# A change to a kernel

A Trainium2 kernel in raw Bass. Each change is traced through the code before it is run; then its result is given, and at the end why.

## The inputs

From the reference program:

~~~python
kernel_name = 'mk_adj_resnorm_d1_adj_r2_4e70a7'
_drawn_inputs = setup_inputs
def setup_inputs(seed: int=0):
    np.random.seed(seed)
    _w = jnp.asarray
    def _rec_inputs():
        import jax
        import jax.numpy as jnp
        _gk = jax.random.key(seed)
        x = -9.806e-05 + 1 * jax.random.normal(jax.random.fold_in(_gk, 1), (8192, 128), jnp.float32)
        _a = jax.random.bernoulli(jax.random.fold_in(_gk, 2), 0.00195312, (8192, 8192))
        _a = jnp.logical_or(_a, jnp.eye(8192, dtype=bool))
        _af = _a.astype(jnp.float32)
        _af = _af * jax.random.uniform(jax.random.fold_in(_gk, 3), (8192, 8192), jnp.float32, 0.05, 1)
        adj = _af
        return (x, adj)
    x, adj = _rec_inputs()
    def _L0_gnn_setup():
        import jax, jax.numpy as jnp
        import numpy as np
        def _lap_mul(A, x):
            d = 1.0 / jnp.sqrt(jnp.sum(A, axis=-1))
            return d[:, None] * (A @ (d[:, None] * x))
        key = jax.random.key(seed)
        k1, k2, k3, k4, k5, k6 = jax.random.split(key, 6)
        N, D_IN, D_OUT = (2048, 128, 128)
        x = jax.random.normal(k1, (N, D_IN), dtype=jnp.float32)
        A = jax.random.uniform(k2, (N, N), dtype=jnp.float32)
        s1 = 1.0 / np.sqrt(D_IN)
        W1 = jax.random.uniform(k3, (D_IN, D_OUT), minval=-s1, maxval=s1, dtype=jnp.float32)
        b1 = jax.random.uniform(k4, (D_OUT,), minval=-s1, maxval=s1, dtype=jnp.float32)
        W2 = jax.random.uniform(k5, (D_IN, D_OUT), minval=-s1, maxval=s1, dtype=jnp.float32)
        b2 = jax.random.uniform(k6, (D_OUT,), minval=-s1, maxval=s1, dtype=jnp.float32)
        return {'x': x, 'A': A, 'W1': W1, 'b1': b1, 'W2': W2, 'b2': b2, 'sigma': 1, 'k': 4}
    _L0_gnn_all = _L0_gnn_setup()
    _L0_gnn_in = {k: v for k, v in _L0_gnn_all.items() if k in ('W1', 'b1', 'W2', 'b2')}
    del _L0_gnn_all
    return {'x': x, 'adj': adj, 'L0_gnn_W1': _L0_gnn_in['W1'], 'L0_gnn_b1': _L0_gnn_in['b1'], 'L0_gnn_W2': _L0_gnn_in['W2'], 'L0_gnn_b2': _L0_gnn_in['b2']}
def setup_inputs(seed=0):
    import zlib
    import numpy as np
    out = dict(_drawn_inputs(seed))
    spreads = {}
    factors = {}
    for name, (base, spread) in spreads.items():
        noise = np.random.default_rng([zlib.crc32(name.encode()), seed]).standard_normal(out[name].shape)
        drawn = base * np.exp(spread * noise) if base else spread * noise
        out[name] = jnp.asarray(drawn.astype(out[name].dtype))
    for name, factor in factors.items():
        out[name] = (out[name] * factor).astype(out[name].dtype)
    return out
~~~

## The kernel

This version passes the check below. Parts that the changes do not touch are left out, as marked.

~~~python
from contextlib import ExitStack
import concourse.bass as bass
from concourse import mybir
F32 = mybir.dt.float32
F32R = mybir.dt.float32r
BF16 = mybir.dt.bfloat16
U32 = mybir.dt.uint32
I32 = mybir.dt.int32
ALU = mybir.AluOpType
ACT = mybir.ActivationFunctionType
AX_X = mybir.AxisListType.X
P = 128
BLK = 512
TPB = BLK // P
GT = 8
KNN = 4
TOP = 8
KEEP = 3
BANKS1 = 6
LAG = 2
EPS_D2 = 1e-10
EPS_LN = 1e-5
ds = bass.ds
def gnn_resnorm(nc, x, xT, adjb, W1, b1, W2, b2, out):
    N, D = x.shape
    NT = N // P
    NB = N // BLK
    NG = NT // GT
    BPG = GT // TPB
    IBS = NB // GT
    QW = 2048
    NQ = N // QW
    HW = 2 * BLK
    NH = N // HW
    NC = NQ * TOP
# ... lines 36 to 42 stand in the diff
        return [(r + KEEP + 1 + k) % NB for k in range(NB)]
    kept_slots = [STREAM + sum(e + 1 for e in range(1, d)) for d in range(1, KEEP + 2)]
    SLOTS1 = kept_slots[KEEP]
    def slot1(r, k):
        if k < PER_ROW:
            use, slot = divmod(r * PER_ROW + k, STREAM)
        else:
            d = k - PER_ROW + 1
            use, at = divmod(r, d + 1)
# ... lines 52 to 68 left out
    for r, jb in pass1:
# ... lines 70 to 78 left out
    with whole:
# ... lines 80 to 82 left out
        def sem(name):
            return whole.enter_context(nc.semaphore(name))
        def psum(name, shape):
            return whole.enter_context(nc.psum_tensor(name, shape, F32))
        sb = maker(whole)
        aggT = sb("aggT", [P, N])
        y1 = sb("y1", [P, NT * D])
        w1 = sb("w1", [P, D])
        w2 = sb("w2", [P, D])
        b1b = sb("b1b", [P, D])
        ident = sb("ident", [P, P])
        ones = sb("ones", [P, P])
        half = sb("half", [P, GT * KNN])
        neghalf = sb("neghalf", [P, GT])
        iota_c = sb("iota_c", [P, NC])
        quarter_at = sb("quarter_at", [P, NC])
        rs_all = sb("rs_all", [P, NT])
        d1_all = sb("d1_all", [P, NT])
        d2_all = sb("d2_all", [P, NT])
        sq_all = sb("sq_all", [P, NT])
        s_all = sb("s_all", [P, NT * KNN])
        nb_all = sb("nb_all", [P, NT * KNN], U32)
# ... lines 105 to 114 stand in the diff
        agg_zeroed = sem("agg_zeroed")
        loaded = [sem(f"loaded{k}") for k in range(SLOTS1)]
        rows_added = sem("rows_added")
# ... lines 118 to 126 left out
        p2_rows = sem("p2_rows")
        usum_ready = sem("usum_ready")
        z_ready = sem("z_ready")
        zstep = sem("zstep")
        z_done = sem("z_done")
# ... lines 132 to 139 stand in the diff
        gram_free = sem("gram_free")
        gram_ready = sem("gram_ready")
        quarter_ready = sem("quarter_ready")
        quarter_keyed = sem("quarter_keyed")
        quarter_free = sem("quarter_free")
        knn_step = sem("knn_step")
        grp_step = sem("grp_step")
        v_ready = sem("v_ready")
# ... lines 148 to 153 stand in the diff
        xg_loaded = sem("xg_loaded")
        xtg_loaded = sem("xtg_loaded")
        psx_ready = sem("psx_ready")
        yw_done = sem("yw_done")
        yw_stored = sem("yw_stored")
        a_loaded = [sem(f"a_loaded{k}") for k in range(IBS * BPG)]
        block_used = sem("block_used")
        prod_ready = sem("prod_ready")
        prod_free = sem("prod_free")
# ... lines 163 to 167 left out
        ofin_ready = sem("ofin_ready")
        fin_ready = sem("fin_ready")
        fin_step = sem("fin_step")
# ... lines 171 to 180 left out
        acc = s1("acc", [P, WB])
        scope.close()
        right = ExitStack()
# ... lines 184 to 202 stand in the diff
        xw_g = s3("xw_g", [P, GT * D])
        stat_h = s3("stat_h", [P, 2, P], F32R)
        stat_l = s3("stat_l", [P, 2, P], F32R)
        cand = s3("cand", [P, 2, NC])
        cand_at = s3("cand_at", [P, GT, NC], U32)
        cand_f = cand_at[:].bitcast(F32)
        pick = s3("pick", [P, GT, NC])
        topv = s3("topv", [P, GT, TOP])
        top_at = s3("top_at", [P, GT, TOP], U32)
        top_f = s3("top_f", [P, GT, KNN])
        nb_f = s3("nb_f", [P, GT, KNN])
# ... lines 214 to 220 stand in the diff
        right.close()
        right = ExitStack()
        sr = maker(right)
        gsum = y1
        rows4 = sr("rows4", [P, 2, 4 * KNN, D], F32, "right")
        idx_c = sr("idx_c", [P, 2, 4 * KNN], U32, "right")
        s_c = sr("s_c", [P, 2, 4 * KNN], F32, "right")
        ofin = sr("ofin", [P, 2, IBS, BLK], F32, "right")
        xb = sr("xb", [P, 2, GT, D], F32, "right")
        res = sr("res", [P, GT, D], F32, "right")
# ... lines 231 to 238 left out
        a_tail = sr("a_tail", [P, IBS * BPG, WB], F32, "right")
# ... lines 240 to 242 left out
        def apart(eng):
            eng.sem_inc(wait_carrier, 1)
# ... lines 245 to 249 left out
        def _(sp):
# ... lines 251 to 259 left out
            for r in range(NB):
                for k, jb in enumerate(columns(r)):
# ... lines 262 to 264 left out
                    sp.dma_start(ring1[:, slot, :], adjb[r, jb]).then_inc(loaded[slot], 16)
                    if r == 0 and k == 0:
                        sp.dma_start(y1[:].rearrange("p (t f) -> p t f", f=D), x_t).then_inc(consts_loaded, 16)
            for m, (ib, jb) in enumerate(pass2):
                if m < R2:
                    slot_free(m, uses1(m))
                else:
                    was_ib, was_jb = pass2[m - R2]
                    if was_jb == NB - 1:
                        sp.wait_ge(p2_rows, was_ib + 1)
                    else:
                        sp.wait_ge(p2_blocks, m - R2 + 1 - was_ib)
                sp.dma_start(ring2[:, m % R2, :], adjb[ib, jb]).then_inc(loaded[m % R2], 16)
            def load_a(g, q, ring, slots):
                s = g * GT + q
                for i in range(IBS * BPG):
                    c, b = divmod(i, BPG)
                    if slots[i] == i and len(set(slots)) == 3:
                        if i == 0:
                            sp.wait_ge(prod_ready, s * IBS + IBS)
                    elif slots[i] != i:
                        sp.wait_ge(block_used, s * IBS + 1)
                    elif b == 0:
                        sp.wait_ge(block_used, s * IBS + c - 1)
                    else:
                        sp.wait_ge(prod_ready, s * IBS + c + 1)
                    sp.dma_start(ring[:, slots[i], :], adjb[q * IBS + c, g * BPG + b]).then_inc(a_loaded[i], 16)
            sp.wait_ge(p2_rows, LONE)
# ... lines 293 to 296 left out
            sp.wait_ge(gram_ready, NH * NT)
            sp.wait_ge(quarter_keyed, NQ * NT)
# ... lines 299 to 302 left out
        def _(pool):
            n = [0]
            def made(ins):
                n[0] += 1
                ins.then_inc(pool_consts, 1)
# ... lines 308 to 320 left out
            with pool.Fori(0, NB) as ib:
                pool.wait_ge(rs_ready, ib + 1)
                pool.tensor_tensor(d1_c[:], rs_c[:], neghalf[:, 0:TPB], ALU.pow).then_inc(d1_ready, 1)
            pool.wait_ge(usum_ready, NB)
            pool.memset(aggT[:], 0.0).then_inc(agg_zeroed, 1)
            def add_squares(t):
                for q in range(NQ):
                    pool.wait_ge(quarter_ready, t * NQ + q + 2)
                    pool.tensor_tensor(keys[:, q, :], keys[:, q, :], sqb[:, q * QW:(q + 1) * QW], ALU.add
                                       ).then_inc(quarter_keyed, 1)
            def store_table(g):
# ... lines 332 to 374 stand in the diff
            pool.wait_ge(yw_stored, 16 * NG)
            with pool.Fori(0, (NT // 4) // 2) as half_s:
                s = half_s * 2
                for par in range(2):
                    pool.wait_ge(gsum_done, s + par + 1)
                    pool.tensor_copy(idx_c[:, par, :], nb_all[:, ds((s + par) * (4 * KNN), 4 * KNN)]
# ... lines 381 to 388 left out
        @block.scalar
        def _(act):
            for count in (gram_free, quarter_ready, ycur_ready):
# ... lines 392 to 398 stand in the diff
                act.activation(rs_c[:], ps_rs[:, 0:TPB], ACT.Copy).then_inc(rs_ready, 1)
                act.activation(rs_all[:, ds(ib * TPB, TPB)], ps_rs[:, 0:TPB], ACT.Copy)
                act.wait_ge(d1_ready, ib + 1)
                for k in range(TPB):
                    ys = y1[:, ds(ib * WB // TPB + k * D, D)]
                    act.activation(ys, ys, ACT.Copy, scale=d1_c[:, k:k + 1])
                act.activation(d1_all[:, ds(ib * TPB, TPB)], d1_c[:], ACT.Copy).then_inc(y1_ready, 1)
            with act.Fori(0, KEEP + 1) as ib:
                row1(ib)
            with act.Fori(0, LONE // BANKS1) as six:
                for k in range(BANKS1):
                    saved = six * BANKS1 + k
                    act.wait_ge(p1_rows, saved + 1)
                    act.activation(aggT[:, ds(saved * BLK, BLK)], banks1[k], ACT.Copy).then_inc(agg_saved, 1)
# ... lines 413 to 425 stand in the diff
                ins.then_inc(stat_ready, 1)
            def scores(t, par, last=False):
                for h in range(NH):
                    act.wait_ge(gram_ready, t * NH + h + 1)
                    q = h // 2
                    if h % 2 == 0:
                        act.wait_ge(quarter_free, t * NQ + q + 1)
                    ins = act.activation(keys[:, q, (h % 2) * HW:(h % 2 + 1) * HW],
                                         gb[:, 2 * (h % 2):2 * (h % 2) + 2, :].rearrange("p a b -> p (a b)"),
                                         ACT.Copy)
                    ins.then_inc(gram_free, 1) if h % 2 == 0 else ins.then_inc(quarter_ready, 1)
                    if h == 0 and not last:
                        stationary(t + 1, 1 - par)
            def load_group(g):
                if not isinstance(g, int) or g > 0:
                    act.wait_ge(yw_stored, 16 * g)
                act.dma_start(xw_g[:], xT[:, ds(g * (GT * P), GT * P)]).then_inc(xtg_loaded, 16)
            def load_x(g):
                act.dma_start(ystage[:], x_t[:, ds(g * GT, GT), :]).then_inc(xg_loaded, 16)
            def exp_group(g):
                act.wait_ge(r_ready, g + 1)
                if not isinstance(g, int) or g > 0:
                    act.wait_ge(ystage_ready, g)
                act.activation(s_g[:].rearrange("p a b -> p (a b)"), r_g[:].rearrange("p a b -> p (a b)"),
                               ACT.Exp, scale=-0.5).then_inc(s_ready, 1)
            def next_rows(g, more=True):
                act.wait_ge(ystage_ready, g + 1)
                act.wait_ge(prod_ready, (g * GT + 1) * IBS)
                act.activation(ycur[:], ystage[:].rearrange("p t f -> p (t f)"), ACT.Copy).then_inc(ycur_ready, 1)
                act.wait_ge(ycur_ready, g + 2)
                if more:
                    load_x(g + 1)
            def group(g, product, first=False, last=False):
                if product:
# ... lines 460 to 468 stand in the diff
                with act.Fori(0, pairs // 2) as half_k:
                    k = half_k * 2
                    scores(g * GT + 2 + k, 0)
                    scores(g * GT + 3 + k, 1)
                if last:
# ... lines 474 to 484 stand in the diff
            with act.Fori(LAG, NG - 1) as g:
# ... lines 486 to 493 stand in the diff
            act.wait_ge(gram_ready, NH * NT)
            act.wait_ge(pool_consts, CONSTS + 1)
            def finish(q, par, more):
# ... lines 497 to 499 left out
                act.dma_start(out_t[:, ds(q * GT, GT), :], y_out[:, par]).then_inc(y_stored[par], 16)
# ... lines 501 to 505 left out
            with act.Fori(0, (GT - 2) // 2) as half_q:
                q = half_q * 2
# ... lines 508 to 512 left out
                act.wait_ge(y_stored[par], 16 * (GT // 2 + 1))
        @block.tensor
        def _(pe):
# ... lines 516 to 522 stand in the diff
                    pe.wait_ge(rows_added, (NB - 1) * (r + 1))
                    if r >= 1:
                        pe.wait_ge(y1_ready, r)
                    for it in range(TPB):
                        for jt in range(TPB):
                            mm = pe.matmul(ps_rs[:, it:it + 1], acc[:, jt * BLK + it * P:jt * BLK + (it + 1) * P],
                                           ones[:, 0:1], start=(jt == 0), stop=(jt == TPB - 1))
                    mm.then_inc(rowsum_ready, 1)
                    continue
                slot, use = slot1(r, columns(r).index(jb))
# ... lines 533 to 535 left out
                if jb >= r:
                    pe.wait_ge(y1_ready, jb + 1)
                for jt in range(TPB):
                    mm = pe.matmul(banks1[r % BANKS1], y1[:, (jb * TPB + jt) * D:(jb * TPB + jt + 1) * D],
# ... lines 540 to 542 left out
                mm.then_inc(p1_rows if done1[r, jb][0] else p1_blocks, 1)
            def z_product(r):
# ... lines 545 to 547 left out
                for it in range(TPB):
                    mm = pe.matmul(ps_z[:, it * D:(it + 1) * D], usum[:, it * P:(it + 1) * P], w1[:],
                                   start=True, stop=True)
                mm.then_inc(z_ready, 1)
            def z_transpose(r):
                pe.wait_ge(z_done, r + 1)
                if r >= 1:
                    pe.wait_ge(zl_done, r)
# ... lines 556 to 569 stand in the diff
                if first and ib >= 1:
# ... lines 571 to 577 stand in the diff
                for z_step, v in z_after.get((ib, jb), ()):
# ... lines 579 to 601 stand in the diff
                        pe.matmul(bank, stat_h[:, par, :], zTh[:, cols], start=True, stop=False)
# ... lines 603 to 675 stand in the diff
            dve.sem_inc(yw_done, 1)
            for r in range(NB):
                before, _ = slot1(r, 0)
                for k in range(1, NB):
# ... lines 680 to 687 left out
                    dve.tensor_tensor(acc[:], ring1[:, before, :] if k == 1 else acc[:], ring1[:, slot, :],
                                      ALU.add).then_inc(rows_added, 1)
            dve.wait_ge(p1_rows, NB)
            dve.wait_ge(consts_loaded, 4 * 16)
            def finish_z(v, ib):
                at = 7 * v
                dve.tensor_copy(d1_z[:], d1_all[:, ds(ib * TPB, TPB)]).then_inc(zstep, 1)
# ... lines 695 to 697 left out
                for it in range(TPB):
                    dve.scalar_tensor_tensor(out=z_c[:, it, :], in0=ps_z[:, it * D:(it + 1) * D],
                                             scalar=d1_z[:, it:it + 1], in1=b1b[:], op0=ALU.mult,
                                             op1=ALU.add).then_inc(zstep, 1)
# ... lines 702 to 706 left out
                for it in range(TPB):
                    ins = dve.tensor_tensor_reduce(out=junk[:, it, :], in0=z_c[:, it, :], in1=z_c[:, it, :],
                                                   scale=1.0, scalar=0.0, op0=ALU.mult, op1=ALU.add,
                                                   accum_out=sq_c[:, it:it + 1])
                ins.then_inc(zstep, 1)
                dve.wait_ge(zstep, at + 7)
                dve.tensor_copy(sq_all[:, ds(ib * TPB, TPB)], sq_c[:]).then_inc(z_done, 1)
                dve.wait_ge(zh_done, v + 1)
                cols = ds(ib * BLK, BLK)
                dve.tensor_tensor(zTl[:, cols], ps_zt, zTh[:, cols].bitcast(F32),
                                  ALU.subtract).then_inc(zl_done, 1)
            for ib in range(LONE, NB):
                v = ib - LONE
                dve.wait_ge(z_ready, v + 1)
                dve.tensor_copy(usum[:], banks1[ib % BANKS1]).then_inc(usum_ready, 1)
                finish_z(v, ib)
            dve.wait_ge(agg_saved, LONE)
            with dve.Fori(0, LONE // 2) as half_two:
                for par in range(2):
# ... lines 726 to 747 stand in the diff
                    dve.wait_ge(quarter_keyed, (g * GT + k) * NQ + q + 1)
                    c8 = cand[:, k % 2, q * TOP:(q + 1) * TOP]
                    apart(dve)
# ... lines 751 to 753 left out
                    dve.max_index(cand_at[:, k, q * TOP:(q + 1) * TOP], c8, keys[:, q, :]
                                  ).then_inc(quarter_free, 1)
                dve.max(topv[:, k, :], cand[:, k % 2, :]).then_inc(knn_step, 1)
# ... lines 757 to 767 stand in the diff
                    dve.wait_ge(r_ready, g)
                dve.wait_ge(knn_step, (g * GT + GT) * (NQ + 1))
                sq = sq_all[:, ds(g * GT, GT)].unsqueeze(2).to_broadcast([P, GT, KNN])
                dve.scalar_tensor_tensor(out=v_g[:], in0=topv[:, :, 0:KNN], scalar=-2.0, in1=sq,
                                         op0=ALU.mult, op1=ALU.add).then_inc(grp_step, 1)
                dve.wait_ge(grp_step, at + 1)
                dve.tensor_scalar(v_g[:], v_g[:], 0.0, EPS_D2, ALU.max, ALU.add).then_inc(v_ready, 1)
# ... lines 775 to 777 left out
                dve.tensor_tensor(cand_f, cand_f, quarter_at[:].unsqueeze(1).to_broadcast([P, GT, NC]),
                                  ALU.add).then_inc(grp_step, 1)
                dve.wait_ge(grp_step, at + 4)
                for k in range(KNN):
# ... lines 782 to 787 left out
                    dve.tensor_tensor(pick[:], pick[:], cand_f, ALU.mult).then_inc(grp_step, 1)
                    dve.wait_ge(grp_step, at + 6 + 3 * k)
                    dve.tensor_reduce(nb_f[:, :, k], pick[:], AX_X, ALU.add).then_inc(grp_step, 1)
# ... lines 791 to 820 stand in the diff
                dve.tensor_copy(s_c[:, par, :], s_all[:, ds(s * (4 * KNN), 4 * KNN)]).then_inc(scal_ready, 1)
                dve.wait_ge(scal_ready, s + 1)
                dve.wait_ge(gathered[par], (s - par) * (4 * KNN * 8) + 16 * 4 * KNN)
                for k in range(KNN):
                    if k:
                        dve.wait_ge(gs_step, s * 3 + k)
                    for i in range(4):
                        to = gsum[:, ds(s * (4 * D) + i * D, D)]
                        j = i * KNN + k
                        if k == 0:
                            ins = dve.tensor_scalar(to, rows4[:, par, j, :], s_c[:, par, j:j + 1], None, ALU.mult)
                        else:
                            ins = dve.scalar_tensor_tensor(out=to, in0=rows4[:, par, j, :],
# ... lines 834 to 860 stand in the diff
                dve.wait_ge(gsum_done, 2 * q + 4)
                if not isinstance(q, int) or q > 0:
# ... lines 863 to 869 stand in the diff
                    dve.wait_ge(b2_loaded, 16)
# ... lines 871 to 877 stand in the diff
                                                   in1=xb[:, par, i, :], op0=ALU.mult, op1=ALU.add)
                ins.then_inc(norm_step, 1)
                dve.wait_ge(norm_step, at + 3)
                for i in range(GT):
                    ins = dve.bn_stats(stats[:, i, :], res[:, i, :])
                ins.then_inc(norm_step, 1)
                dve.wait_ge(norm_step, at + 4)
                apart(dve)
                for i in range(GT):
                    ins = dve.bn_aggr(mv[:, i, :], stats[:, i, :])
                ins.then_inc(var_ready, 1)
# ... lines 889 to 892 left out
                for i in range(GT):
                    ins = dve.tensor_scalar(y_out[:, par, i, :], res[:, i, :], mv[:, i, 0:1], rstd[:, i:i + 1],
                                            ALU.subtract, ALU.mult)
                ins.then_inc(y_ready, 1)
# ... lines 897 to 929 left out
~~~

## The check

Each version is built for the chip and then run in the instruction-level simulator with its race detector on. The run must end, and the outputs must be finite and agree with the reference within bounds. A version can fail by a data race, a semaphore race, a deadlock, NaN or inf, wrong values, a read of memory that it has not written, or a refusal by the build. The simulator fills memory that was never written with NaN and refuses most reads of bytes that still belong to an earlier tile.

## Change 1, to the kernel above

~~~diff
--- before.py
+++ after.py
@@ -36,7 +36,7 @@
     STREAM = 7
     PER_ROW = NB - KEEP
     LONE = NB - 1 - KEEP
-    R2 = 6
+    R2 = 4
     WB = TPB * BLK
     assert D == P and IBS == 2 and NB == 16 and NG > LAG + 1 and LONE % BANKS1 == 0
     def columns(r):
@@ -105,10 +105,10 @@
         rs_c = sb("rs_c", [P, TPB])
         d1_c = sb("d1_c", [P, TPB])
         gb = psum("gb", [P, 4, BLK])
-        pp = psum("pp", [P, 2, BLK])
-        px = psum("px", [P, 2, BLK])
+        pp = psum("pp", [P, 2, IBS, BLK])
+        px = pp[:, 1]
         ps_rs, ps_z, ps_zt = (gb[:, k, :] for k in range(3))
-        banks1 = [px[:, 0, :], px[:, 1, :], gb[:, 3, :], pp[:, 1, :], gb[:, 1, :], gb[:, 2, :]]
+        banks1 = [px[:, 0, :], px[:, 1, :], gb[:, 3, :], pp[:, 0, 1, :], gb[:, 1, :], gb[:, 2, :]]
         consts_loaded = sem("consts_loaded")
         pool_consts = sem("pool_consts")
         wait_carrier = sem("wait_carrier")
@@ -132,8 +132,7 @@
         zt_ready = sem("zt_ready")
         zh_done = sem("zh_done")
         zl_done = sem("zl_done")
-        sq_step = sem("sq_step")
-        diag_ready = sem("diag_ready")
+        zsq_ready = sem("zsq_ready")
         sqb_ready = sem("sqb_ready")
         sqb_done = sem("sqb_done")
         stat_ready = sem("stat_ready")
@@ -148,6 +147,7 @@
         r_ready = sem("r_ready")
         s_ready = sem("s_ready")
         pool_step = sem("pool_step")
+        d2_ready = sem("d2_ready")
         ystage_ready = sem("ystage_ready")
         ycur_ready = sem("ycur_ready")
         nb_ready = sem("nb_ready")
@@ -184,19 +184,20 @@
         sr = maker(right)
         zTh = sr("zTh", [P, N], F32R, "right")
         zTl = sr("zTl", [P, N], F32R, "right")
+        sqb = sr("sqb", [P, N], F32, "right")
         scope = ExitStack()
         s2 = maker(scope)
         ring2 = s2("ring2", [P, R2, WB])
         usum = s2("usum", [P, BLK])
         z_c = s2("z_c", [P, TPB, D])
         junk = s2("junk", [P, TPB, D])
+        zsq = s2("zsq", [P, BLK])
         d1_z = s2("d1_z", [P, TPB])
         sq_c = s2("sq_c", [P, TPB])
         scope.close()
         scope = ExitStack()
         s3 = maker(scope)
         keys = y1[:, :].rearrange("p (s w) -> p s w", w=QW)
-        sqb = sr("sqb", [P, N], F32, "right")
         a_ring = s3("a_ring", [P, 3, WB])
         ycur = s3("ycur", [P, GT * D])
         ystage = s3("ystage", [P, GT, D])
@@ -214,7 +215,6 @@
         v_g = s3("v_g", [P, GT, KNN])
         r_g = s3("r_g", [P, GT, KNN])
         s_g = s3("s_g", [P, GT, KNN])
-        sq_c4 = s3("sq_c4", [P, 2, TPB])
         sum_a = s3("sum_a", [P, GT])
         sum_b = s3("sum_b", [P, GT])
         d2_g = s3("d2_g", [P, GT])
@@ -332,43 +332,51 @@
                 pool.wait_ge(yw_done, g + 2)
                 pool.dma_start(yw_t[:, ds(g * GT, GT), :], xw_g[:].rearrange("p (t f) -> p t f", f=D)
                                ).then_inc(yw_stored, 16)
-            def weights(g):
+            def distance_root(g):
                 pool.wait_ge(v_ready, g + 1)
                 pool.tensor_tensor(r_g[:].rearrange("p a b -> p (a b)"), v_g[:].rearrange("p a b -> p (a b)"),
                                    half[:], ALU.pow).then_inc(r_ready, 1)
+            def row_weights(g):
                 pool.wait_ge(s_ready, g + 1)
                 pool.tensor_copy(s_all[:, ds(g * (GT * KNN), GT * KNN)], s_g[:].rearrange("p a b -> p (a b)"))
                 pool.tensor_tensor(sum_a[:], s_g[:, :, 0], s_g[:, :, 1], ALU.add).then_inc(pool_step, 1)
                 pool.tensor_tensor(sum_b[:], s_g[:, :, 2], s_g[:, :, 3], ALU.add).then_inc(pool_step, 1)
-                pool.wait_ge(pool_step, 5 * g + 2)
+                pool.wait_ge(pool_step, 4 * g + 2)
                 pool.tensor_tensor(sum_a[:], sum_a[:], sum_b[:], ALU.add).then_inc(pool_step, 1)
-                pool.wait_ge(pool_step, 5 * g + 3)
+                pool.wait_ge(pool_step, 4 * g + 3)
                 pool.tensor_tensor(sum_b[:], sum_a[:], rs_all[:, ds(g * GT, GT)], ALU.add).then_inc(pool_step, 1)
-                pool.wait_ge(pool_step, 5 * g + 4)
+                pool.wait_ge(pool_step, 4 * g + 4)
                 pool.wait_ge(yw_done, g + 1)
-                pool.tensor_tensor(d2_g[:], sum_b[:], neghalf[:], ALU.pow).then_inc(pool_step, 1)
-                pool.wait_ge(pool_step, 5 * g + 5)
+                pool.tensor_tensor(d2_g[:], sum_b[:], neghalf[:], ALU.pow).then_inc(d2_ready, 1)
+            def scaled_rows(g):
+                pool.wait_ge(d2_ready, g + 1)
                 pool.tensor_copy(d2_all[:, ds(g * GT, GT)], d2_g[:])
                 pool.wait_ge(xg_loaded, 16 * (g + 1))
                 pool.tensor_tensor(ystage[:], ystage[:], d2_g[:].unsqueeze(2).to_broadcast([P, GT, D]),
                                    ALU.mult).then_inc(ystage_ready, 1)
-            def group(g, first=False, second=False):
+            def group(g, first=False):
                 add_squares(g * GT)
                 add_squares(g * GT + 1)
                 if not first:
-                    if not second:
-                        store_table(g - 2)
-                    weights(g - 1)
-                with pool.Fori(2, GT) as k:
+                    distance_root(g - 1)
+                add_squares(g * GT + 2)
+                if not first:
+                    row_weights(g - 1)
+                add_squares(g * GT + 3)
+                if not first:
+                    scaled_rows(g - 1)
+                with pool.Fori(4, GT) as k:
                     add_squares(g * GT + k)
-            pool.wait_ge(sqb_done, NB + 2)
+                if not first:
+                    store_table(g - 1)
+            pool.wait_ge(sqb_done, NB)
             group(0, first=True)
-            group(1, second=True)
-            with pool.Fori(2, NG) as g:
+            with pool.Fori(1, NG) as g:
                 group(g)
-            store_table(NG - 2)
-            weights(NG - 1)
+            distance_root(NG - 1)
+            row_weights(NG - 1)
             store_table(NG - 1)
+            scaled_rows(NG - 1)
             pool.wait_ge(gram_ready, NH * NT)
             pool.memset(eps_c[:], EPS_LN).then_inc(pool_consts, 1)
             pool.wait_ge(nb_ready, NG)
@@ -392,7 +400,6 @@
                 act.sem_inc(count, 1)
             for count in y_stored:
                 act.sem_inc(count, 16)
-            act.sem_inc(sqb_done, 2)
             act.wait_ge(consts_loaded, 4 * 16)
             def row1(ib):
                 act.wait_ge(rowsum_ready, ib + 1)
@@ -413,13 +420,18 @@
                     row1(saved + (KEEP + 1))
             act.wait_ge(rowsum_ready, NB)
             act.wait_ge(p1_rows, NB)
-            def high_part(v, ib):
+            def high_part(v, ib, par):
                 act.wait_ge(zt_ready, v + 2)
+                act.activation(zsq[:], ps_zt, ACT.Square).then_inc(zsq_ready, 1)
                 act.activation(zTh[:, ds(ib * BLK, BLK)], ps_zt, ACT.Copy).then_inc(zh_done, 1)
-            with act.Fori(0, NB - LONE) as v:
-                high_part(v, v + LONE)
-            with act.Fori(0, LONE) as ib:
-                high_part(ib + (NB - LONE), ib)
+                act.wait_ge(sqb_ready, v + 1)
+                act.activation(sqb[:, ds(ib * BLK, BLK)], px[:, par, :], ACT.Copy, scale=-0.5).then_inc(sqb_done, 1)
+            with act.Fori(0, (NB - LONE) // 2) as half_v:
+                for par in range(2):
+                    high_part(half_v * 2 + par, half_v * 2 + (LONE + par), par)
+            with act.Fori(0, LONE // 2) as half_b:
+                for par in range(2):
+                    high_part(half_b * 2 + (NB - LONE + par), half_b * 2 + par, par)
             def stationary(t, par):
                 for dst, src in ((stat_h, zTh), (stat_l, zTl)):
                     ins = act.activation(dst[:, par, :], src[:, ds(t * P, P)].bitcast(F32), ACT.Copy)
@@ -460,9 +472,7 @@
                     next_rows(g - LAG)
                 scores(g * GT, 0)
                 scores(g * GT + 1, 1)
-                if first:
-                    load_x(0)
-                else:
+                if not first:
                     exp_group(g - 1)
                     load_group(g - 1)
                 pairs = GT - 2 if not last else GT - 4
@@ -474,11 +484,8 @@
                     scores(g * GT + GT - 2, 0)
                     scores(g * GT + GT - 1, 1, last=True)
             act.wait_ge(zl_done, NB)
-            with act.Fori(0, NB // 2) as half_b:
-                for par in range(2):
-                    b = half_b * 2 + par
-                    act.wait_ge(sqb_ready, b + 3)
-                    act.activation(sqb[:, ds(b * BLK, BLK)], px[:, par, :], ACT.Copy).then_inc(sqb_done, 1)
+            act.wait_ge(p2_rows, LONE)
+            load_x(0)
             stationary(0, 0)
             group(0, False, first=True)
             group(1, False)
@@ -486,8 +493,8 @@
                 group(g, True)
             group(NG - 1, True, last=True)
             next_rows(NG - 2)
+            load_group(NG - 1)
             exp_group(NG - 1)
-            load_group(NG - 1)
             next_rows(NG - 1, more=False)
             def norm_load(q, par):
                 act.dma_start(xb[:, par], x_t[:, ds(q * GT, GT), :]).then_inc(xb_loaded[par], 16)
@@ -516,7 +523,6 @@
             pe.wait_ge(pool_consts, CONSTS)
             for count in (z_ready, zt_ready):
                 pe.sem_inc(count, 1)
-            pe.sem_inc(sqb_ready, 2)
             begun = set()
             for r, jb in pass1:
                 if jb is None:
@@ -556,14 +562,22 @@
                 for it in range(TPB):
                     mm = pe.transpose(ps_zt[:, it * P:(it + 1) * P], z_c[:, it, :], ident[:])
                 mm.then_inc(zt_ready, 1)
+            def z_squares(r):
+                pe.wait_ge(zsq_ready, r + 1)
+                if r >= 2:
+                    pe.wait_ge(sqb_done, r - 1)
+                mm = pe.matmul(px[:, r % 2, :], ones[:], zsq[:], start=True, stop=True)
+                mm.then_inc(sqb_ready, 1)
             FULL = NB - LONE
             z_after = {}
             for v in range(FULL):
                 z_after.setdefault((0, KEEP + 1 + 3 * v), []).append((z_product, v))
-                z_after.setdefault((0, KEEP + 3 + 3 * v), []).append((z_transpose, v))
+                z_after.setdefault((0, KEEP + 2 + 3 * v), []).append((z_transpose, v))
+                z_after.setdefault((0, KEEP + 3 + 3 * v), []).append((z_squares, v))
             for ib in range(1, LONE):
                 z_after.setdefault((ib, ib + KEEP + 1), []).append((z_product, FULL + ib - 1))
-                z_after.setdefault((ib, min(ib + KEEP + 3, NB - 1)), []).append((z_transpose, FULL + ib - 1))
+                z_after.setdefault((ib, min(ib + KEEP + 2, NB - 1)), []).append((z_transpose, FULL + ib - 1))
+                z_after.setdefault((ib, min(ib + KEEP + 3, NB - 1)), []).append((z_squares, FULL + ib - 1))
             pe.wait_ge(agg_saved, LONE)
             for m, (ib, jb) in enumerate(pass2):
                 first = jb == ib + KEEP + 1
@@ -571,7 +585,7 @@
                     pe.wait_ge(usum_ready, FULL + ib - 1)
                 pe.wait_ge(loaded[m % R2], 16 * (uses1(m % R2) + m // R2 + 1))
                 for jt in range(TPB):
-                    mm = pe.matmul(pp[:, ib % 2, :], y1[:, (jb * TPB + jt) * D:(jb * TPB + jt + 1) * D],
+                    mm = pe.matmul(pp[:, 0, ib % 2, :], y1[:, (jb * TPB + jt) * D:(jb * TPB + jt + 1) * D],
                                    ring2[:, m % R2, jt * BLK:(jt + 1) * BLK],
                                    start=(first and jt == 0), stop=(jb == NB - 1 and jt == TPB - 1))
                 mm.then_inc(p2_rows if jb == NB - 1 else p2_blocks, 1)
@@ -579,23 +593,15 @@
                     z_step(v)
             z_product(NB - 1)
             z_transpose(NB - 1)
-            with pe.Fori(0, NB // 2) as half_b:
-                for par in range(2):
-                    b = half_b * 2 + par
-                    pe.wait_ge(diag_ready, b + 1)
-                    pe.wait_ge(sqb_done, b + 1)
-                    mm = pe.matmul(px[:, par, :], ones[:], ystage[:, par * TPB:(par + 1) * TPB, :].rearrange(
-                        "p a b -> p (a b)"), start=True, stop=True)
-                    mm.then_inc(sqb_ready, 1)
+            z_squares(NB - 1)
             pe.wait_ge(zl_done, NB)
             pe.sem_inc(prod_ready, IBS)
-            def scores(t, par):
-                pe.wait_ge(stat_ready, t + 1)
-                for h in range(NH):
+            def score_quarter(t, par, q):
+                for h in range(2 * q, 2 * q + 2):
                     if h % 2 == 0:
-                        pe.wait_ge(gram_free, t * NQ + h // 2 + 1)
+                        pe.wait_ge(gram_free, t * NQ + q + 1)
                     else:
-                        pe.wait_ge(quarter_ready, t * NQ + h // 2 + 1)
+                        pe.wait_ge(quarter_ready, t * NQ + q + 1)
                     for c in range(2):
                         bank = gb[:, 2 * (h % 2) + c, :]
                         cols = slice((2 * h + c) * BLK, (2 * h + c + 1) * BLK)
@@ -603,73 +609,80 @@
                         pe.matmul(bank, stat_h[:, par, :], zTl[:, cols], start=False, stop=False)
                         mm = pe.matmul(bank, stat_l[:, par, :], zTh[:, cols], start=False, stop=True)
                     mm.then_inc(gram_ready, 1)
-            def product(s, c, tail=False, last=False):
-                if last:
-                    pe.wait_ge(ofin_ready, (s - (NG - 1) * GT - 1) * IBS + c + 1)
-                else:
-                    pe.wait_ge(prod_free, s * IBS + c + 1)
-                for b in range(BPG):
-                    i = c * BPG + b
-                    a = (a_tail if tail else a_ring)[:, i if tail else i % 3, :]
-                    pe.wait_ge(a_loaded[i], (s + 1) * 16)
-                    for jt in range(TPB):
-                        k = b * TPB + jt
-                        mm = pe.matmul(pp[:, c, :], ycur[:, k * D:(k + 1) * D], a[:, jt * BLK:(jt + 1) * BLK],
-                                       start=(k == 0), stop=(k == GT - 1))
-                    mm.then_inc(prod_ready if b == BPG - 1 else block_used, 1)
-            def x_w2(g):
+            def a_block(s, par, i, tail=False, last=False):
+                c, b = divmod(i, BPG)
+                if b == 0:
+                    if last:
+                        pe.wait_ge(ofin_ready, (s - (NG - 1) * GT - 2) * IBS + c + 1)
+                    else:
+                        pe.wait_ge(prod_free, s * IBS + c + 1)
+                a = (a_tail if tail else a_ring)[:, i if tail else i % 3, :]
+                pe.wait_ge(a_loaded[i], (s + 1) * 16)
+                for jt in range(TPB):
+                    k = b * TPB + jt
+                    mm = pe.matmul(pp[:, par, c, :], ycur[:, k * D:(k + 1) * D], a[:, jt * BLK:(jt + 1) * BLK],
+                                   start=(k == 0), stop=(k == GT - 1))
+                mm.then_inc(prod_ready if b == BPG - 1 else block_used, 1)
+            def x_w2(g, banks):
                 pe.wait_ge(xtg_loaded, 16 * (g + 1))
-                pe.wait_ge(yw_done, g + 1)
                 for k in range(GT):
-                    mm = pe.matmul(px[:, k // TPB, (k % TPB) * D:(k % TPB + 1) * D], xw_g[:, k * P:(k + 1) * P],
+                    mm = pe.matmul(banks[:, k // TPB, (k % TPB) * D:(k % TPB + 1) * D], xw_g[:, k * P:(k + 1) * P],
                                    w2[:], start=True, stop=True)
                 mm.then_inc(psx_ready, 1)
+            def tile(g, k, par, product):
+                pe.wait_ge(stat_ready, g * GT + k + 1)
+                for q in range(NQ):
+                    score_quarter(g * GT + k, par, q)
+                    if product:
+                        if q == 0:
+                            pe.wait_ge(ycur_ready, g - LAG + 2)
+                        a_block((g - LAG) * GT + k, par, q)
+            def group(g, product, first=False):
+                with pe.Fori(0, GT // 2 - 1) as half_k:
+                    for par in range(2):
+                        tile(g, half_k * 2 + par, par, product)
+                tile(g, GT - 2, 0, product)
+                if not first:
+                    if product:
+                        pe.wait_ge(prod_free, ((g - LAG) * GT + GT - 2) * IBS + 2 * IBS)
+                    x_w2(g - 1, px)
+                    if product:
+                        pe.wait_ge(yw_done, g + 1)
+                tile(g, GT - 1, 1, product)
+            assert IBS * BPG == NQ
+            group(0, False, first=True)
+            group(1, False)
+            with pe.Fori(LAG, NG) as g:
+                group(g, True)
+            pe.wait_ge(quarter_ready, NQ * NT + 1)
+            pe.wait_ge(gram_free, NQ * NT + 1)
+            x_w2(NG - 1, gb[:, 2:4, :])
+            def tail_step(s, par, last=False):
+                for i in range(IBS * BPG):
+                    a_block(s, par, i, tail=True, last=last)
+            pe.wait_ge(ycur_ready, NG - LAG + 2)
             with pe.Fori(0, GT // 2) as half_k:
-                k = half_k * 2
-                scores(k, 0)
-                scores(k + 1, 1)
-            with pe.Fori(0, GT // 2) as half_k:
-                k = half_k * 2
-                scores(k + GT, 0)
-                scores(k + GT + 1, 1)
-            x_w2(0)
-            with pe.Fori(LAG, NG) as g:
-                with pe.Fori(0, GT // 2) as half_k:
-                    k = half_k * 2
-                    for par in range(2):
-                        scores(g * GT + k + par, par)
-                        pe.wait_ge(ycur_ready, g - LAG + 2)
-                        for c in range(IBS):
-                            product((g - LAG) * GT + k + par, c)
-                x_w2(g - 1)
-            pe.wait_ge(ycur_ready, NG - LAG + 2)
-            for c in range(IBS):
-                product((NG - LAG) * GT, c, tail=True)
-            x_w2(NG - 1)
-            with pe.Fori(1, GT) as k:
-                for c in range(IBS):
-                    product((NG - LAG) * GT + k, c, tail=True)
+                for par in range(2):
+                    tail_step(half_k * 2 + ((NG - LAG) * GT + par), par)
             def last_product(q, par):
                 pe.wait_ge(ofin_ready, IBS * (q + 1))
                 pe.wait_ge(fin_step, q + 1)
                 for c in range(IBS):
                     for it in range(TPB):
-                        mm = pe.matmul(px[:, c, it * D:(it + 1) * D], ofin[:, par, c, it * P:(it + 1) * P],
-                                       w2[:], start=True, stop=True)
+                        mm = pe.matmul(gb[:, 2 * par + c, it * D:(it + 1) * D],
+                                       ofin[:, par, c, it * P:(it + 1) * P], w2[:], start=True, stop=True)
                 mm.then_inc(fin_ready, 1)
-            end = (NG - 1) * GT
+            def last_step(q, par, last):
+                for i in range(IBS * BPG):
+                    if i == BPG and (last or par):
+                        last_product(q - 1, 1 - par)
+                    a_block(q + (NG - 1) * GT, par, i, tail=True, last=last)
             pe.wait_ge(ycur_ready, NG + 1)
-            product(end, 0, True)
-            product(end, 1, True)
-            product(end + 1, 0, True, True)
-            last_product(0, 0)
-            product(end + 1, 1, True, True)
+            last_step(0, 0, False)
+            last_step(1, 1, False)
             with pe.Fori(1, GT // 2) as half_q:
-                q = half_q * 2
                 for par in range(2):
-                    product(q + end + par, 0, True, True)
-                    last_product(q + par - 1, 1 - par)
-                    product(q + end + par, 1, True, True)
+                    last_step(half_q * 2 + par, par, True)
             last_product(GT - 1, 1)
         @block.vector
         def _(dve):
@@ -726,22 +739,11 @@
                     ib = half_two * 2 + par
                     dve.wait_ge(p2_rows, ib + 1)
                     dve.wait_ge(z_ready, ib + (NB - LONE + 1))
-                    dve.tensor_tensor(usum[:], pp[:, par, :], aggT[:, ds(ib * BLK, BLK)],
+                    dve.tensor_tensor(usum[:], pp[:, 0, par, :], aggT[:, ds(ib * BLK, BLK)],
                                       ALU.add).then_inc(usum_ready, 1)
                     finish_z(ib + (NB - LONE), ib)
-            dve.wait_ge(p2_rows, LONE)
-            with dve.Fori(0, NB // 2) as half_b:
-                for par in range(2):
-                    b = half_b * 2 + par
-                    dve.wait_ge(sqb_ready, b + 1)
-                    dve.tensor_copy(sq_c4[:, par, :], sq_all[:, ds(b * TPB, TPB)]).then_inc(sq_step, 1)
-                    dve.wait_ge(sq_step, b + 1)
-                    for k in range(TPB):
-                        ins = dve.tensor_scalar(ystage[:, par * TPB + k, :], ident[:], sq_c4[:, par, k:k + 1],
-                                                -0.5, ALU.mult, ALU.mult)
-                    ins.then_inc(diag_ready, 1)
             dve.sem_inc(quarter_free, NQ)
-            dve.sem_inc(prod_free, IBS)
+            dve.sem_inc(prod_free, 2 * IBS)
             def neighbours(g, k):
                 at = (g * GT + k) * (NQ + 1)
                 for q in range(NQ):
@@ -757,11 +759,11 @@
                 dve.wait_ge(knn_step, at + NQ + 1)
                 apart(dve)
                 dve.max_index(top_at[:, k, :], topv[:, k, :], cand[:, k % 2, :])
-            def add_product(s, q, c):
+            def add_product(s, q, c, par):
                 dve.wait_ge(prod_ready, s * IBS + c + 1 + IBS)
                 cols = q * IBS * BLK + c * BLK
                 cols = ds(cols, BLK) if not isinstance(cols, int) else slice(cols, cols + BLK)
-                dve.tensor_tensor(aggT[:, cols], aggT[:, cols], pp[:, c, :], ALU.add).then_inc(prod_free, 1)
+                dve.tensor_tensor(aggT[:, cols], aggT[:, cols], pp[:, par, c, :], ALU.add).then_inc(prod_free, 1)
             def distances(g):
                 at = g * 16
                 if not isinstance(g, int) or g > 0:
@@ -791,30 +793,30 @@
                 dve.wait_ge(grp_step, at + 16)
                 dve.tensor_copy(nb_all[:, ds(g * (GT * KNN), GT * KNN)], nb_f[:].rearrange("p a b -> p (a b)")
                                 ).then_inc(nb_ready, 1)
-            def table_rows(g):
+            def table_rows(g, banks):
                 dve.wait_ge(psx_ready, g + 1)
-                dve.wait_ge(ystage_ready, g + 1)
+                dve.wait_ge(d2_ready, g + 1)
                 for c in range(2):
                     ins = dve.tensor_tensor(
                         xw_g[:, c * BLK:(c + 1) * BLK].rearrange("p (t f) -> p t f", f=D),
-                        px[:, c, :].rearrange("p (t f) -> p t f", f=D),
+                        banks[:, c, :].rearrange("p (t f) -> p t f", f=D),
                         d2_g[:, c * TPB:(c + 1) * TPB].unsqueeze(2).to_broadcast([P, TPB, D]), ALU.mult)
                 ins.then_inc(yw_done, 1)
-            def group(g, product):
+            def group(g, product, first=False):
                 for k in range(GT):
                     neighbours(g, k)
                     if product:
                         for c in range(IBS):
-                            add_product((g - LAG) * GT + k, k, c)
+                            add_product((g - LAG) * GT + k, k, c, k % 2)
+                    if k == GT - 2 and not first:
+                        table_rows(g - 1, px)
                 distances(g)
             dve.wait_ge(pool_consts, CONSTS)
-            group(0, False)
+            group(0, False, first=True)
+            dve.wait_ge(agg_zeroed, 1)
             group(1, False)
-            table_rows(0)
-            dve.wait_ge(agg_zeroed, 1)
             with dve.Fori(LAG, NG) as g:
                 group(g, True)
-                table_rows(g - 1)
             dve.wait_ge(gram_ready, NH * NT)
             dve.sem_inc(gsum_done, 2)
             def sum_neighbours(s, par):
@@ -834,27 +836,21 @@
                                                            scalar=s_c[:, par, j:j + 1], in1=to,
                                                            op0=ALU.mult, op1=ALU.add)
                     ins.then_inc(gsum_done if k == KNN - 1 else gs_step, 1)
-            s0 = (NG - LAG) * GT
-            add_product(s0, 0, 0)
-            add_product(s0, 0, 1)
-            table_rows(NG - 1)
+            def step(q, par):
+                for c in range(IBS):
+                    add_product(q + (NG - LAG) * GT, q, c, par)
+            table_rows(NG - 1, gb[:, 2:4, :])
             dve.wait_ge(yw_done, NG + 1)
-            dve.sem_inc(fin_step, 1)
-            sum_neighbours(0, 0)
-            add_product(s0 + 1, 1, 0)
-            add_product(s0 + 1, 1, 1)
-            sum_neighbours(1, 1)
-            with dve.Fori(1, GT // 2) as half_q:
-                q = half_q * 2
+            dve.sem_inc(fin_step, 2)
+            with dve.Fori(0, GT // 2) as half_q:
                 for par in range(2):
-                    add_product(q + s0 + par, q + par, 0)
-                    add_product(q + s0 + par, q + par, 1)
-                    sum_neighbours(q + par, par)
+                    step(half_q * 2 + par, par)
+                    sum_neighbours(half_q * 2 + par, par)
             def complete(q, par):
                 for c in range(IBS):
                     dve.wait_ge(prod_ready, (q + (NG - 1) * GT) * IBS + c + 1 + IBS)
                     dve.tensor_tensor(ofin[:, par, c, :], aggT[:, ds(q * (IBS * BLK) + c * BLK, BLK)],
-                                      pp[:, c, :], ALU.add).then_inc(ofin_ready, 1)
+                                      pp[:, par, c, :], ALU.add).then_inc(ofin_ready, 1)
             def norm(q, par):
                 at = q * 5
                 dve.wait_ge(fin_ready, q + 1)
@@ -863,7 +859,7 @@
                     dve.wait_ge(y_ready, q)
                 for c in range(IBS):
                     ins = dve.tensor_tensor(res[:, c * TPB:(c + 1) * TPB, :].rearrange("p t f -> p (t f)"),
-                                            px[:, c, :], gsum[:, ds(q * (GT * D) + c * BLK, BLK)], ALU.add)
+                                            gb[:, 2 * par + c, :], gsum[:, ds(q * (GT * D) + c * BLK, BLK)], ALU.add)
                 ins.then_inc(fin_step, 1)
                 dve.tensor_copy(d2_f[:], d2_all[:, ds(q * GT, GT)]).then_inc(norm_step, 1)
                 if isinstance(q, int) and q == 0:
@@ -871,7 +867,7 @@
                 dve.wait_ge(xb_loaded[par], (q - par) * 8 + 16)
                 dve.tensor_tensor(xb[:, par], xb[:, par], b2b[:].unsqueeze(1).to_broadcast([P, GT, D]),
                                   ALU.add).then_inc(norm_step, 1)
-                dve.wait_ge(fin_step, q + 2)
+                dve.wait_ge(fin_step, q + 3)
                 dve.wait_ge(norm_step, at + 2)
                 for i in range(GT):
                     ins = dve.scalar_tensor_tensor(out=res[:, i, :], in0=res[:, i, :], scalar=d2_f[:, i:i + 1],
~~~

### Trace

1. Hunks in order.
 - R2 goes 6→4.
 - PSUM: `pp` [P,2,IBS,BLK], `px = pp[:, 1]`, `banks1[3] = pp[:, 0, 1, :]`.
 - Semaphores: `sq_step` and `diag_ready` leave; `zsq_ready` and `d2_ready` arrive.
 - SBUF: `sqb` is allocated before `ring2`, `zsq` is added, `sq_c4` removed.
 - Pool: `weights` splits in three; `store_table(g - 1)` moves to the group's end.
 - ACT: `high_part` makes `zsq` and `sqb`; `load_x(0)` and `load_group(NG - 1)` move.
 - PE: `z_squares`, products interleaved with score quarters, `x_w2` before tile 7, tail in two parities.
 - DVE: diagonal block gone, `prod_free` seeded with 4, `table_rows` at k=6, final reads from `gb`.

2. Space. Constants: NT=64, NB=16, NG=8, NQ=4, LONE=12. PSUM is 4+4 banks, as before. SBUF bytes: `aggT`+`y1` 65536, visible small tensors about 6080, `zTh`+`zTl`+`sqb` 98304. The s2 scope is ring2 32768 + four times 2048 + 32 = 40992. The s3 scope reaches a_ring 24576 + three times 4096 + stat 2048 + cand 256 + cand_at, pick 2048 + topv, top_at 512 = 41728 before its small tensors. It already coexisted with `sqb`, so the larger phase is the old one, and it shrinks by 32 bytes. The new s2 phase is smaller.

3. Does the earlier `sqb`, or the region freed by R2=4, hit pass-1 data? ACT writes `zsq` and `sqb` after `rowsum_ready >= NB` and `p1_rows >= NB`; these cover PE reads of ring slots and acc, and the DVE adds before them. DVE writes `usum` after `p1_rows >= NB` and its own adds. The SP formula `m - R2 + 1 - was_ib` follows R2: at m=4, was=(0,4), it needs p2_blocks 1. Closed.

4. Pass-1 banks. Rows 12..15 sit in px0, px1, gb3, pp[0,1]. `z_squares(0)` writes px0; it follows zsq_ready 1, zt, z_done 1, which is after DVE copied row 12. `z_squares(1)` likewise follows row 13's copy. Pass-2 row 1 writes pp[0,1] after `usum_ready >= 4`, so row 15 is copied. Row 0 uses pp[0,0], which is not in banks1.

5. Handshake of the squares. ACT: Square, Copy with zh_done, then `wait_ge(sqb_ready, v + 1)`. PE: `zsq_ready >= r+1`, and for r≥2 `sqb_done >= r-1`. At r=2 it needs sqb_done 1, ACT's read of px0. ACT cannot overwrite zsq before the matmul of v completes. At r=15 it needs 14, the read of v=13 in px1. PE order is product, transpose, squares even at (11,15), by insertion order. DVE's subtraction needs only zh_done, issued before ACT blocks, so no cycle. Parity: v=4+2h+par is even for par=0. Columns: v 0..3 go to ib 12..15, v 4..15 to 0..11. Value: ones times zsq is the sum of z² over features, scaled -0.5, the same quantity as the removed diagonal product. Pool waits sqb_done 16.

6. Aliasing into s3. `ystage` lies at 28–32 KiB, ring2 slot 3; `load_x(0)` follows `p2_rows >= LONE`. a_ring covers slots 0–2 and SP has the same wait. xw_g and stat lie over usum, z_c, junk; ACT holds zl_done 16. `cand` begins at 38912, exactly over `zsq`; DVE writes it only after quarter_keyed, which follows ACT's scores and hence sqb_ready 16.

7. Product buffers. The seed is 4. `a_block` s,c waits prod_free 2s+c+1, so 2s+c-3 real adds, which is exactly (s-2,c), the same bank. First case for par 1: s=1 at g=2 passes on the seed alone. Is table_rows(0)'s read of px ordered before it? Tile 16, q=1 waits gram_free 66; ACT's tile-16 copy first waited quarter_free 65, 61 real increments, i.e. DVE inside tile 15, after table_rows(0) at tile 14. Ordered.

8. `x_w2(g - 1, px)` in group g. The wait prod_free is ((g-2)*8+6)*2+4; at g=2 it is 16, so 12 adds, s=0..5. Tile 7 then waits yw_done g+1=3: seed 1 plus table_rows 0 and 1. DVE reaches table_rows after neighbours 6 and product 6, both issued by PE before. d2_ready g comes from Pool after tile 2's squares. No cycle. In group 1 the yw_done wait is absent, but tile 7 has no product; step 7 covers the next write.

9. Pool. pool_step has 4 increments per group and waits 4g+2..4. d2_g rewriting waits yw_done g+1; at g=1 that is 2, table_rows(0). scaled_rows(1) needs xg_loaded 32, from next_rows(0) at ACT group 2. load_group(1) waits yw_stored 16, from store_table(0) ending Pool's group 1, needing yw_done 2. s_g reuse waits ystage_ready; r_g reuse follows s_ready.

10. SP's unchanged a_ring waits against the new order: i=0 waits prod_ready 2s+2, seed 2, all of s-1 finished; i=3 reuses slot 0 after block_used 2s+1. The PE order is still blocks 0,1,2,3.

11. End of the scoring. ACT: next_rows(6), load_group(7) on yw_stored 112, exp_group(7). PE holds gram_free and quarter_ready 257 before `x_w2(7, gb[:, 2:4])`, so ACT has left gb. DVE table_rows(7) waits psx_ready 8 and d2_ready 8; Pool's row_weights gives it before store_table(7). scaled_rows(7) then needs load_x(7), already issued. ycur_ready reaches 8 for s=48, later 9 for s=56; next_rows(7) wants prod_ready 114, 112 real, all s<56.

12. Last group. s=57 waits prod_free 115 and 116, the adds of 55. s=58 waits ofin_ready 1 and 2, complete(0). last_product(q) waits fin_step q+1 with seed 2: q=1 overwrites gb2,3 after table_rows(7); q=2 needs norm(0)'s read of gb0,1. norm waits q+3, its own new increment. last_product(0) needs only complete(0), so blocks 2,3 of s=57 are not starved. The calls of complete and norm are in left-out lines; their printed bodies agree with these counts.

13. Removed waits. DVE formerly saw ystage_ready before reading d2_g; d2_ready replaces it, after s_all's copy. d2_all's last copy reaches norm through ystage_ready, ycur_ready and prod_ready.

14. No fault is established. The riskiest new access is PE reusing `pp[:, 1]` for both x_w2 and odd products; `pe.wait_ge(yw_done, g + 1)` and the prod_free wait before x_w2 close it, with the quarter_free chain covering group 1. The forecast is a pass, with residual doubt in the unseen tail order.

Verdict before the run: it passes the check (chance of passing: 85 in 100).

### Result

The version passed the check.

## Why change 1 passed

A near version failed with a data race:

~~~text
PsumBankConflict: PSUM bank conflict (core 0): PE WRITE(pp) and the earlier DVE READ(pp) both use PSUM bank 6, partitions 0-31, and nothing orders them: the earlier instruction is DVE instruction #781 and engine PE is only synchronized with DVE instructions through #776.
Prior Instruction I-7838 : DVE TensorTensor wait:S[prod_ready]>=R[DVE_tmp_7835] out=[dt.float32@aggT_set+5120:[[8192, 128], [1, 512]]] in=[dt.float32@aggT_set+5120:[[8192, 128], [1, 512]], dt.float32@pp_set+1024:[[2048, 128], [1, 512]]] op=AluOpType.add  update:S[prod_free]++1
[cut]
~~~

From that version to this one:

~~~diff
--- before.py
+++ after.py
@@ -645,5 +645,5 @@
                 if not first:
                     if product:
-                        pe.wait_ge(prod_free, ((g - LAG) * GT + GT - 2) * IBS + IBS)
+                        pe.wait_ge(prod_free, ((g - LAG) * GT + GT - 2) * IBS + 2 * IBS)
                     x_w2(g - 1, px)
                     if product:
~~~

`px = pp[:, 1]` gives `x_w2(g - 1, px)` the two banks that odd products use. Before it, in the looped groups, stands `pe.wait_ge(prod_free, ((g - LAG) * GT + GT - 2) * IBS + 2 * IBS)`. At g=2 that is 16. Less the seed of 4, it means 12 adds, so both banks of s=5, the last odd product before `x_w2`, have been read.

The near version has `+ IBS`, so it waits for 14: 10 adds, s=0 to 4. Block c=1 of s=6 already waits for 14, so the line adds nothing. The score waits do not help: at tile 22 the last quarter rests on DVE's `quarter_free` for tile 21, q=2, which precedes s=5's adds.

The message shows this pair. Its DVE read takes `pp_set+1024`, which is `pp[:, 1, 0, :]`, into `aggT_set+5120`, q=5 and c=0, and updates `prod_free`. Bank 6 is the first bank of `px`. The PE write is likely the first matmul of `x_w2`, since the excerpt prints only "PE WRITE(pp)".

The deciding rule, that PE and DVE accesses to one bank need an order, comes from the message. The Trainium skill's PSUM page adds that the chip does not arbitrate such a collision. Afterwards `pe.wait_ge(yw_done, g + 1)` keeps the next odd product off `px` until `table_rows` has read it.

The trace in hindsight. The forecast was right. Step 8 decided it: its 16, 12 adds and s=0..5 recount correctly, and it is the very wait that the near version weakens. Step 7 closes group 1, where no product wait stands: tile 16's `gram_free` 66 rests on `quarter_free` 65, hence 61 real increments, after `table_rows(0)`. Step 14 named the right buffer and lines. Step 12 rested partly on left-out lines, the calls of `complete` and `norm`; the pass settles that doubt for the checker only.

To carry over. When a PSUM scratch view is made to share banks with one parity of a double-buffered product, subtract the semaphore's seed and check that the wait before the scratch write covers the last read of that parity, beyond what the preceding block's own wait already gives.
